# A change to a kernel

A Trainium2 kernel in raw Bass. Each change is traced through the code before it is run; then its result is given, and at the end why.

## The inputs

From the reference program:

~~~python
kernel_name = 'mk_decoder_postln_d2_seqx_r4_9d2732'
~~~

The reference program's inputs, by name, type and shape:

~~~text
x: float32 [4, 512, 256]
ctx_512: float32 [4, 1601, 128]
L0_attn_in_proj_weight: float32 [768, 256]
L0_attn_in_proj_bias: float32 [768]
L0_attn_out_proj_weight: float32 [256, 256]
L0_attn_out_proj_bias: float32 [256]
L0_xattn_Wq: float32 [256, 256]
L0_xattn_bq: float32 [256]
L0_xattn_Wk: float32 [128, 256]
L0_xattn_bk: float32 [256]
L0_xattn_Wv: float32 [128, 256]
L0_xattn_bv: float32 [256]
L0_ffn_w_router: float32 [16, 256]
L0_ffn_gate_up_proj: float32 [16, 256, 1024]
L0_ffn_down_proj: float32 [16, 512, 256]
L0_ffn_w_gate: float32 [512, 256]
L0_ffn_w_up: float32 [512, 256]
L0_ffn_w_down: float32 [256, 512]
L1_attn_wq_w: float32 [256, 256]
L1_attn_wq_b: float32 [256]
L1_attn_wk_w: float32 [256, 256]
L1_attn_wk_b: float32 [256]
L1_attn_wv_w: float32 [256, 256]
L1_attn_wv_b: float32 [256]
L1_attn_wo_w: float32 [256, 256]
L1_attn_wo_b: float32 [256]
L1_xattn_Wq: float32 [256, 256]
L1_xattn_bq: float32 [256]
L1_xattn_Wk: float32 [128, 256]
L1_xattn_bk: float32 [256]
L1_xattn_Wv: float32 [128, 256]
L1_xattn_bv: float32 [256]
L1_xattn_Wo: float32 [256, 256]
L1_xattn_bo: float32 [256]
L1_ffn_Wq: float32 [256, 256]
L1_ffn_routers: float32 [255, 256]
L1_ffn_leaf_keys: float32 [256, 256]
L1_ffn_leaf_values: float32 [256, 256]
L1_ffn_Wout_w: float32 [256, 256]
L1_ffn_Wout_b: float32 [256]
~~~

## The kernel

This version passes the check below. Parts that the changes do not touch are left out, as marked.

~~~python
from contextlib import ExitStack
import numpy as np
import concourse.bass as bass
from concourse import mybir
F32 = mybir.dt.float32
BF16 = mybir.dt.bfloat16
I32 = mybir.dt.int32
ALU = mybir.AluOpType
ACT = mybir.ActivationFunctionType
AX = mybir.AxisListType.X
P = 128
B, L, D = 4, 512, 256
N = B * L
T = N // P
TB = L // P
KD = D // P
# ... lines 17 to 19 left out
E, F = 16, 512
FC = F // P
BANK = 512
EPS = 1e-5
SCALE = HD ** -0.5
G = 4
GROUPS = B * H // G
VW = 32
K_PARTS = (0, 1, 2, 0, 1, 0)
Q_PARTS = (0, 0, 0, 1, 1, 2)
QK_ROWS = HD * len(K_PARTS)
ETILES = (N - E) // P + E
CHUNKS = T // 2
PAIR_TILES = lambda c: [2 * c, 2 * c + 1]
def ctx_rows(kt):
    return min(P, CTX - kt * P)
# ... lines 36 to 48 stand in the diff
        self.ve = sb(name + "_ve", [P, ring, tc], F32)
        self.rstd = sb(name + "_rstd", [P, ring, tc], F32)
        self.s_cT_ps = sem(name + "_cT_ps")
        self.s_cT = sem(name + "_cT")
        self.s_proj = sem(name + "_proj")
        self.s_xb = sem(name + "_xb")
        self.s_r = sem(name + "_r")
        self.s_st = sem(name + "_st")
        self.s_mv = sem(name + "_mv")
        self.s_ve = sem(name + "_ve")
        self.s_rstd = sem(name + "_rstd")
        self.s_xn = sem(name + "_xn")
        self.s_xT_ps = sem(name + "_xT_ps")
        self.s_xT = sem(name + "_xT")
    def ps(self, which, c):
        width = 2 * BANK // self.ring
        at = self.banks[which] * BANK + c % self.ring * width
# ... lines 66 to 69 left out
    def pool_residual(self, pool, c, add):
        x = self.env.x
        for t in self.tiles(c):
            last = pool.tensor_tensor(x[:, t, :], x[:, t, :], add(t), ALU.add)
        last.then_inc(self.s_xb, 1)
    def turn(self, pe, ps, i, src):
        for k in range(KD):
            at = (k * self.tc + i) * P
            last = pe.transpose(ps[:, at:at + P], src[:, k * P:(k + 1) * P], self.env.ident)
        return last
    def pe_in(self, pe, c, nat, ready):
        self.free(pe, self.s_cT, c)
        if self.shared and c > self.behind:
            pe.wait_ge(self.s_xT, c - self.behind)
        for i in range(self.tc):
            ready(i)
            last = self.turn(pe, self.ps(0, c), i, nat(i))
        last.then_inc(self.s_cT_ps, 1)
    def act_in(self, act, c):
        act.wait_ge(self.s_cT_ps, c + 1)
        self.free(act, self.s_proj, c)
        act.activation(self.cT[:, c % self.ring, :, :].rearrange("p k n -> p (k n)"), self.ps(0, c),
                       ACT.Copy).then_inc(self.s_cT, 1)
    def pe_proj(self, pe, c, w, lhs=None):
        if lhs is None:
            pe.wait_ge(self.s_cT, c + 1)
            lhs = lambda i, k: self.cT[:, c % self.ring, k, i * P:(i + 1) * P]
        self.free(pe, self.s_r, c)
        for i in range(self.tc):
            for k in range(self.kc):
                last = pe.matmul(self.ps(1, c)[:, i * D:(i + 1) * D], lhs(i, k), w(k),
                                 start=(k == 0), stop=(k == self.kc - 1))
        last.then_inc(self.s_proj, 1)
    def x_chunk(self, c):
        ts = self.tiles(c)
        return self.env.x[:, ts[0]:ts[-1] + 1:ts[1] - ts[0], :]
    def dve_sum(self, dve, c, biased=True):
        dve.wait_ge(self.s_proj, c + 1)
        if biased:
            dve.wait_ge(self.s_xb, c + 1)
        self.free(dve, self.s_xn, c)
        dve.tensor_tensor(self.r[:, c % self.ring, :, :], self.ps(1, c).rearrange("p (t n) -> p t n", t=self.tc),
                          self.x_chunk(c), ALU.add).then_inc(self.s_r, 1)
    def dve_stats(self, dve, c, ready=None):
        u = c % self.ring
        dve.wait_ge(ready or self.s_r, c + 1)
        for i in range(self.tc):
            dve.bn_stats(self.st[:, u, i, :], self.r[:, u, i, :]).then_inc(self.s_st, 1)
        dve.wait_ge(self.s_st, self.tc * (c + 1))
        for i in range(self.tc):
            last = dve.bn_aggr(self.mv[:, u, i, :], self.st[:, u, i, :])
        last.then_inc(self.s_mv, 1)
        dve.wait_ge(self.s_mv, c + 1)
        dve.tensor_scalar(self.ve[:, u, :], self.mv[:, u, :, 1], EPS, None, ALU.add).then_inc(self.s_ve, 1)
    def pool_rstd(self, pool, c):
        u = c % self.ring
        pool.wait_ge(self.s_ve, c + 1)
        pool.tensor_tensor(self.rstd[:, u, :], self.ve[:, u, :], self.env.mhalf[:, 0:self.tc], ALU.pow).then_inc(self.s_rstd, 1)
    def dve_apply(self, dve, c):
        u = c % self.ring
        dve.wait_ge(self.s_rstd, c + 1)
        for i, t in enumerate(self.tiles(c)):
            last = dve.tensor_scalar(self.env.x[:, t, :], self.r[:, u, i, :], self.mv[:, u, i, 0:1],
                                     self.rstd[:, u, i:i + 1], ALU.subtract, ALU.mult)
        last.then_inc(self.s_xn, 1)
    def dve_norm(self, dve, c):
        self.dve_stats(dve, c)
        self.dve_apply(dve, c)
    def pe_out(self, pe, c):
        pe.wait_ge(self.s_xn, c + 1)
        self.free(pe, self.s_xT, c)
        for i, t in enumerate(self.tiles(c)):
            last = self.turn(pe, self.ps(2, c), i, self.env.x[:, t, :])
        last.then_inc(self.s_xT_ps, 1)
    def act_out(self, act, c):
        act.wait_ge(self.s_xT_ps, c + 1)
        ts = self.tiles(c)
        xT = self.env.xT[:, :, :].rearrange("p k (t n) -> p k t n", n=P)[:, :, ts[0]:ts[-1] + 1:ts[1] - ts[0], :]
        width = self.tc * P
        for k in range(KD):
            last = act.activation(xT[:, k], self.ps(2, c)[:, k * width:(k + 1) * width].rearrange("p (t n) -> p t n", n=P),
                                  ACT.Copy)
        last.then_inc(self.s_xT, 1)
def slot_runs(slots):
    runs = []
    for i, j in enumerate(slots):
# ... lines 156 to 162 left out
class Split:
    def __init__(self, env, c, name, width, bias, dst, slots, ring, rope=None, width_of=None):
        self.env, self.width, self.bias, self.dst, self.rope, self.ring = env, width, bias, dst, rope, ring
        self.width_of = width_of or (lambda n: width)
        self.slots, self.per = slots, len(slot_runs(slots(0)))
        sb, sem = env.alloc(c)
        self.parts = sb(name + "_parts", [P, ring, 3, width], BF16)
        self.rest = sb(name + "_rest", [P, ring, width], F32)
        if rope:
# ... lines 172 to 174 left out
        self.s_full = sem(name + "_full")
# ... lines 176 to 182 left out
    def freed(self, pe, n):
        pe.wait_ge(self.s_rot if self.rope else self.s_rest, n + 1)
    def act_hi(self, act, n, ps):
# ... lines 186 to 188 left out
        if self.rope:
            act.wait_ge(self.s_whole, n + 1)
            act.activation(self.parts[:, u, 0, 0:self.width_of(n)], self.whole[:, u, :], ACT.Copy).then_inc(self.s_hi, 1)
        else:
            act.wait_ge(self.s_full, n + 1)
            act.activation(self.parts[:, u, 0, 0:self.width_of(n)], ps, ACT.Identity, bias=self.bias(n)).then_inc(self.s_hi, 1)
    def act_mid(self, act, n):
        act.wait_ge(self.s_rest, n + 1)
        act.activation(self.parts[:, n % self.ring, 1, 0:self.width_of(n)], self.rest[:, n % self.ring, 0:self.width_of(n)], ACT.Copy).then_inc(self.s_mid, 1)
    def dve_rot(self, dve, n, full, ps_a, ps_b):
        u = n % self.ring
        ba, bb = self.bias(n)
        dve.wait_ge(self.s_full, full)
        if n >= self.ring:
            dve.wait_ge(self.s_whole, n - self.ring + 1)
        dve.scalar_tensor_tensor(self.ta[:, u, :], ps_a, ba, self.rope(n)[0], ALU.add, ALU.mult)
        dve.scalar_tensor_tensor(self.tb[:, u, :], ps_b, bb, self.rope(n)[1], ALU.add, ALU.mult).then_inc(self.s_rot, 1)
    def dve_rest(self, dve, n, ps=None):
        u = n % self.ring
        dve.wait_ge(self.s_hi, n + 1)
        if n >= self.ring:
            dve.wait_ge(self.s_lo, n - self.ring + 1)
        if self.rope:
            dve.tensor_tensor(self.rest[:, u, 0:self.width_of(n)], self.whole[:, u, :], self.parts[:, u, 0, 0:self.width_of(n)],
                              ALU.subtract).then_inc(self.s_rest, 1)
        else:
            dve.scalar_tensor_tensor(self.rest[:, u, 0:self.width_of(n)], ps, self.bias(n), self.parts[:, u, 0, 0:self.width_of(n)],
                                     ALU.add, ALU.subtract).then_inc(self.s_rest, 1)
    def pool_whole(self, pool, n):
        u = n % self.ring
        pool.wait_ge(self.s_rot, n + 1)
        if n >= self.ring:
            pool.wait_ge(self.s_rest, n - self.ring + 1)
        pool.tensor_tensor(self.whole[:, u, :], self.ta[:, u, :], self.tb[:, u, :], ALU.add).then_inc(self.s_whole, 1)
    def pool_lo(self, pool, n):
        u = n % self.ring
        pool.wait_ge(self.s_mid, n + 1)
        pool.tensor_tensor(self.parts[:, u, 2, 0:self.width_of(n)], self.rest[:, u, 0:self.width_of(n)], self.parts[:, u, 1, 0:self.width_of(n)],
                           ALU.subtract).then_inc(self.s_lo, 1)
    def sp_out(self, sp, n):
        sp.wait_ge(self.s_lo, n + 1)
        dst = self.dst(n)
        for s0, slots, j, same in slot_runs(self.slots(n)):
            src = self.parts[:, n % self.ring, j:j + (1 if same else slots), 0:self.width_of(n)]
            if same:
                src = src.to_broadcast([P, slots, self.width_of(n)])
            sp.dma_start(dst[:, s0:s0 + slots, :], src).then_inc(self.s_out[n % self.ring], 16)
    def sp_end(self, sp, blocks):
        for u in range(self.ring):
            sp.wait_ge(self.s_out[u], 16 * self.per * ((blocks - u + self.ring - 1) // self.ring))
class Values:
    def __init__(self, env, c, name, items, bias, dst):
        self.env, self.items, self.bias, self.dst = env, items, bias, dst
        sb, sem = env.alloc(c)
# ... lines 243 to 245 left out
        self.s_full = sem(name + "_vfull")
        self.s_read = sem(name + "_vread")
        self.s_v = sem(name + "_v")
# ... lines 249 to 254 left out
    def pool_init(self, pool):
        v = self.v[:, :, :, :].rearrange("p u k n -> p (u k n)")
        pool.memset(v, 0.0).then_inc(self.s_zero, 1)
        pool.wait_ge(self.s_zero, 1)
        pool.memset(v.rearrange("p (h w) -> p h w", w=VW)[:, :, HD:HD + 1], 1.0).then_inc(self.s_ones, 1)
    def dve_copy(self, dve, n, ps):
        b, kts, rows = self.items[n]
        k = len(kts)
        if n == 0:
            dve.wait_ge(self.s_ones, 1)
        dve.wait_ge(self.s_full, n + 1)
        if n >= 2:
            dve.wait_ge(self.s_out[n % 2], self.sent_before[n])
        out = self.v[0:rows, n % 2, 0:k, :].rearrange("p k (h w) -> p (k h) w", w=VW)[:, :, 0:HD]
        src = ps[0:rows, 0:k * D].rearrange("p (k n) -> p k n", k=k)
        for i in range(k):
            last = dve.tensor_tensor(out[:, i * H:(i + 1) * H, :], src[:, i, :].rearrange("p (h d) -> p h d", d=HD),
                                     self.bias[0:rows, :].rearrange("p (h d) -> p h d", d=HD), ALU.add)
        last.then_inc(self.s_v, 1)
    def act_copy(self, act, n, ps):
# ... lines 275 to 278 left out
        act.wait_ge(self.s_full, n + 1)
# ... lines 280 to 282 left out
        act.activation(out, ps[0:rows, 0:k * D].rearrange("p (h d) -> p h d", d=HD), ACT.Copy).then_inc(self.s_read, 1)
    def pool_bias(self, pool, n):
# ... lines 285 to 289 left out
        last.then_inc(self.s_v, 1)
    def sp_out(self, sp, n):
        b, kts, rows = self.items[n]
        sp.wait_ge(self.s_v, n + 1)
        for i, kt in enumerate(kts):
            sp.dma_start(self.dst[b * G:(b + 1) * G, kt * P:kt * P + rows, :].rearrange("g p n -> p g n"),
                         self.v[0:rows, n % 2, i, :].rearrange("p (g n) -> p g n", g=G)).then_inc(self.s_out[n % 2], 16)
# ... lines 297 to 299 left out
def l0_attn(nc, env):
    w, PS = env.w, env.PS
    W3 = 3 * D
    tiles = lambda c: [s * TB + c for s in range(B)]
# ... lines 304 to 306 left out
    vitems = [(b, kts, ctx_rows(kts[-1])) for b in range(B) for kts in ((0, 1, 2, 3), (4, 5, 6, 7), (8, 9, 10, 11), (12,))]
# ... lines 308 to 310 left out
    with ExitStack() as c_:
        sb, sem = env.alloc(c_)
        tail = Tail(env, c_, "t0", (2, 0, 2), tiles, KD)
# ... lines 314 to 316 left out
        val = Values(env, c_, "xv", vitems, w["x_bv"], env.vx)
# ... lines 318 to 332 left out
        s_xT = [sem(f"ld_xT{c}") for c in range(TB)]
# ... lines 334 to 339 left out
        s_zd = sem("zero_dram", keep=True)
# ... lines 341 to 349 left out
        with nc.Block() as block:
            @block.sync
            def _(sp):
                sp.dma_start(env.cf[:, 0:CF_FIRST], env.d["cf"][:, 0:CF_FIRST]).then_inc(s_const, 16)
                for c in range(TB):
                    for k in range(KD):
                        sp.dma_start(env.xT[:, k, :].rearrange("p (s c n) -> p s c n", s=B, c=TB)[:, :, c, :],
                                     env.d["xT"].rearrange("(k p) (s c n) -> k c p s n", p=P, s=B, c=TB)[k][c]
                                     ).then_inc(s_xT[c], 16)
# ... lines 359 to 371 left out
            def _(pe):
                def project(c, s):
# ... lines 374 to 376 left out
                    if s == 0:
                        pe.wait_ge(s_xT[c], 16 * KD)
                        if c >= 2:
                            pe.wait_ge(tail.s_r, c - 1)
# ... lines 381 to 393 left out
                def pair(p):
# ... lines 395 to 404 left out
                    last.then_inc(keys.s_full, 1)
                    vb, kts, rows = vitems[p]
                    pe.wait_ge(s_c[vb], 16)
                    if p >= 1:
                        pe.wait_ge(val.s_read, p)
# ... lines 410 to 413 left out
                    last.then_inc(val.s_full, 1)
# ... lines 415 to 440 left out
            def _(act):
                for n, (dst, src) in enumerate(env.loads["a"]):
                    act.dma_start(dst, src).then_inc(s_wa if n >= 2 else s_w0, 16)
                for dst, src in env.loads["c"]:
                    act.dma_start(dst, src).then_inc(s_wc, 16)
# ... lines 446 to 454 left out
                def pair(p):
                    if p == 0:
                        act.wait_ge(s_wa, 16 * (len(env.loads["a"]) - 2))
                    keys.act_hi(act, p, K_PS[:, 0:kcut(p)[1] - kcut(p)[0]])
                    val.act_copy(act, p, V_PS)
                    keys.act_mid(act, p)
# ... lines 461 to 485 left out
            def _(pool):
# ... lines 487 to 496 left out
                def pair(p):
                    keys.pool_lo(pool, p)
                    val.pool_bias(pool, p)
# ... lines 500 to 508 left out
            def _(dve):
# ... lines 510 to 514 left out
                def pair(p):
                    keys.dve_rest(dve, p, K_PS[:, 0:kcut(p)[1] - kcut(p)[0]])
# ... lines 517 to 568 left out
                dve.scalar_tensor_tensor(bparts[:, :], brow[:, 1, :], env.ident[0:3, 2:3], brow[:, 0, :],
                                         ALU.mult, ALU.add).then_inc(s_bp, 1)
# ... lines 571 to 573 left out
def l0_xattn(nc, env):
    w, PS = env.w, env.PS
# ... lines 576 to 580 left out
    with ExitStack() as c_:
        sb, sem = env.alloc(c_)
# ... lines 583 to 618 left out
        s_r = sem("c0_r")
# ... lines 620 to 623 left out
        s_xT = sem("c0_xT")
        ROUNDS = ((0, 8), (8, CT))
        SPLIT = BANK // P
        bank = lambda n: PS[:, n * BANK:(n + 1) * BANK]
        with nc.Block() as block:
            @block.sync
            def _(sp):
                full = (CT - 1) * P
                for b in range(B):
                    sp.dma_start(ctx_sb[:, b, 0:CT - 1, :],
                                 env.d["ctx"][b, 0:full, :].rearrange("(k p) n -> p k n", p=P)).then_inc(s_c[b], 16)
                    sp.dma_start(ctx_sb[0:ctx_rows(CT - 1), b, CT - 1, :], env.d["ctx"][b, full:CTX, :]).then_inc(s_c[b], 16)
            @block.tensor
            def _(pe):
# ... lines 638 to 691 left out
                def project(t):
                    pe.wait_ge(s_z, t + 1)
                    if t >= 1:
                        pe.wait_ge(s_xT, t)
# ... lines 696 to 726 left out
            def _(act):
                for n in range(NQ):
                    b, m = divmod(n, KD)
                    act.wait_ge(s_qps, n + 1)
                    act.activation(qT[:, m, b * L:(b + 1) * L], bank(n % 4), ACT.Identity,
                                   bias=w["c0_bq"][:, m:m + 1]).then_inc(s_q, 1)
# ... lines 733 to 743 left out
                for t in range(T + 3):
                    if 1 <= t <= T:
                        turned(t - 1, 0)
                    if t >= 3:
                        act.wait_ge(s_xps, t - 2)
                        act.activation(env.xT[:, :, (t - 3) * P:(t - 2) * P],
                                       O_PS[:, D:2 * D].rearrange("p (k n) -> p k n", k=KD), ACT.Copy).then_inc(s_xT, 1)
# ... lines 751 to 760 left out
            def _(pool):
                for t in range(T):
                    last = pool.tensor_tensor(env.x[:, t, :], env.x[:, t, :], w["c0_bv"], ALU.add)
                last.then_inc(s_xb, 1)
                for t in range(T):
                    pool.wait_ge(s_ve, t + 1)
                    pool.tensor_tensor(rstd[:, :], ve[:, :], env.mhalf[:, 0:1], ALU.pow).then_inc(s_rstd, 1)
            @block.vector
            def _(dve):
# ... lines 770 to 786 left out
                def norm(t):
# ... lines 788 to 792 left out
                    dve.scalar_tensor_tensor(r[:, t % 2, :], O_PS[:, 0:D], rinv[:, t:t + 1], env.x[:, t, :],
                                             ALU.mult, ALU.add).then_inc(s_r, 1)
                    dve.wait_ge(s_r, t + 1)
                    link(dve.bn_stats(st[:, :], r[:, t % 2, :]))
                    link(dve.bn_aggr(mv[:, :], st[:, :]))
                    dve.tensor_scalar(ve[:, :], mv[:, 1:2], EPS, None, ALU.add).then_inc(s_ve, 1)
# ... lines 799 to 801 left out
                for b in range(B):
                    dve.wait_ge(s_fps, b + 1)
                    dve.tensor_copy(qk[:, b * L:(b + 1) * L], bank(4 + b % 2)).then_inc(s_f, 1)
# ... lines 805 to 814 left out
def l0_ffn(nc, env):
    w, PS = env.w, env.PS
    R = 3
    with ExitStack() as c_:
        sb, sem = env.alloc(c_)
        iota, thr, iota32 = env.iota16, env.thr16, env.iota32
        tiles = lambda c: list(range(c * TB, (c + 1) * TB))
        hT = sb("hT", [P, FC, N], F32)
        slot = sb("slot", [P, T], I32)
        xs = sb("xs", [P, T, D], F32)
# ... lines 825 to 836 left out
        s_scat = sem("f_scat", keep=True)
# ... lines 838 to 868 left out
        with ExitStack() as c2:
# ... lines 870 to 888 left out
            with nc.Block() as block:
                @block.sync
                def _(sp):
                    for dst, src in env.loads["1"]:
                        sp.dma_start(dst, src).then_inc(s_l1, 16)
                    sp.wait_ge(s_l1, 16 * len(env.loads["1"]))
# ... lines 895 to 911 left out
                def _(act):
                    for n, (dst, src) in enumerate(env.loads["f"]):
                        act.dma_start(dst, src).then_inc(s_fw if n else s_fr, 16)
                    act.wait_ge(s_top, 1)
                    act.activation(en[:, :], top[:, :], ACT.Exp, scale=-1.0).then_inc(s_ex, 1)
                    for n in range(ROUTE_ITEMS):
                        shared_act(act, n)
                @block.gpsimd
                def _(pool):
                    pool.wait_ge(s_slot, 1)
                    for t in range(T):
                        pool.wait_ge(s_xs, t + 1)
                        pool.indirect_dma_start(out=env.xg, out_offset=bass.IndirectOffsetOnAxis(ap=slot[:, t:t + 1], axis=0),
                                                in_=xs[:, t, :], in_offset=None).then_inc(s_scat, 16)
                    pool.wait_ge(s_scat, 16 * T)
                @block.vector
                def _(dve):
# ... lines 929 to 952 left out
                    for t in range(T):
                        dve.tensor_scalar(xs[:, t, :], env.x[:, t, :], sg[:, t:t + 1], None, ALU.mult).then_inc(s_xs, 1)
# ... lines 955 to 960 left out
                    for n in range(4):
                        a, b, d = n % 2, (n + 1) % 2, 1 << n
                        link(dve.tensor_tensor(cs[:, b, E:2 * E], cs[:, a, E:2 * E], cs[:, a, E - d:2 * E - d], ALU.add))
                    end = cs[:, 0, E:2 * E]
                    link(dve.tensor_tensor(st[:, :], end, nt[:, :], ALU.subtract))
                    link(dve.scalar_tensor_tensor(sbase[:, :], st[:, :], float(P), PS[:, BANK:BANK + E], ALU.mult, ALU.add))
                    link(dve.tensor_tensor(lt[:, :, :], pre[:, 0:T, :], sbase[:, :].unsqueeze(1).to_broadcast([P, T, E]), ALU.add))
                    link(dve.tensor_tensor(lg[:, :, :], lt[:, :, :], oh[:, :, :], ALU.mult))
                    link(dve.tensor_reduce(sf[:, :], lg[:, :, :], AX, ALU.add))
                    dve.tensor_copy(slot[:, :], sf[:, :]).then_inc(s_slot, 1)
                    link(dve.tensor_tensor(le[:, :, :], end[0:1, :].unsqueeze(1).to_broadcast([1, ETILES, E]),
                                           iota32[0:1, :].unsqueeze(2).to_broadcast([1, ETILES, E]), ALU.is_le))
                    link(dve.tensor_reduce(tf[:, :], le[:, :, :], AX, ALU.add))
# ... lines 974 to 977 left out
        with ExitStack() as c2:
            sb2, sem2 = env.alloc(c2)
            wgu = sb2("wgu", [P, R, KD, 2 * F], F32)
            wdn = sb2("wdn", [P, R, FC, D], F32)
# ... lines 982 to 984 left out
            ht = sb2("ht", [P, R, FC, P], F32)
            yt = sb2("yt", [P, R, D], F32)
            s_ldx = [sem2(f"e_ldx{u}") for u in range(R)]
            s_ldw = [sem2(f"e_ldw{u}") for u in range(R)]
            s_ldd = [sem2(f"e_ldd{u}") for u in range(R)]
            s_tps = sem2("e_tps")
            s_t = sem2("e_t")
            s_gu = sem2("e_gu")
            s_g = sem2("e_g")
            s_h = sem2("e_h")
            s_yps = sem2("e_yps")
            s_y = sem2("e_y")
            s_yo = [sem2(f"e_yo{u}", keep=True) for u in range(R)]
# ... lines 998 to 1002 left out
            with nc.Block() as block:
                @block.sync
                def _(sp):
                    expert = lambda j: sp.value_load(table[0:1, bass.ds(j, 1)], min_val=0, max_val=E - 1)
# ... lines 1007 to 1031 left out
                def _(pe):
# ... lines 1033 to 1038 left out
                    def gate_up(j, u, n):
                        pe.wait_ge(s_ldw[u], 16 * (n + 1))
                        pe.wait_ge(s_t, j + 2)
                        for f in range(2 * FC):
# ... lines 1043 to 1046 left out
                    def down(j, u, n):
# ... lines 1048 to 1050 left out
                        for f in range(FC):
                            last = pe.matmul(Y_PS[:, 0:D], ht[:, u, f, :], wdn[:, u, f, :],
                                             start=(f == 0), stop=(f == FC - 1))
# ... lines 1054 to 1117 left out
                            out(j - 1, m, i)
                    for j in range(ROUNDS * R + 1, ETILES):
                        hidden(j, j % R)
                        out(j - 1, (j - 1) % R, (j - 1) // R)
                    out(LAST, LAST % R, LAST // R)
                @block.gpsimd
                def _(pool):
                    def out(j, u):
                        pool.wait_ge(s_y, j + 2)
                        pool.dma_start(env.yg_t[j], yt[:, u, :]).then_inc(s_yo[u], 16)
                    with pool.Fori(0, ETILES // R) as i:
                        for u in range(R):
                            out(i * R + u, u)
                    for j in range(ETILES // R * R, ETILES):
# ... lines 1132 to 1244 stand in the diff
    PS = env.PS
    KT = -(-NK // P)
    R = 3
    STEPS = KT * G
    rows = lambda kt: min(P, NK - kt * P)
    q0 = lambda kt: kt * P if causal else 0
    CUTS = -(-NK // BANK)
    KU = -(-NK // CUTS)
    units = [(h, qt, e) for h in range(G) for qt in range(TB) for e in range(CUTS)]
    keys_of = lambda qt, e: (0, (qt + 1) * P) if causal else (e * KU, min((e + 1) * KU, NK))
    R1 = 4
    U = len(units)
    EARLY = U // 2 + 2 * causal
    M_STEP = (U - EARLY) * STEPS // U + 3
    S1 = STEPS + 1
# ... lines 1260 to 1263 left out
    KLOADS = 1 if causal else len(K_PARTS)
# ... lines 1265 to 1268 left out
    with ExitStack() as c:
        sb, sem = env.alloc(c)
        Kst = sb(name + "_K", [P, R, G, NK], BF16)
        Qst = sb(name + "_Q", [P, R, G, L], BF16)
        Vg = sb(name + "_V", [P, R, KT, G * VW], F32)
        Pr = sb(name + "_P", [P, R, G, L], F32)
# ... lines 1275 to 1281 left out
        s_v = [sem(f"{name}_v{u}") for u in range(R)]
# ... lines 1283 to 1295 left out
        with nc.Block() as block:
            @block.sync
            def _(sp):
                def load_kq(g, u):
# ... lines 1300 to 1302 left out
                    else:
                        for j, part in enumerate(K_PARTS):
                            sp.dma_start(Kst[j:QK_ROWS:len(K_PARTS), u, :, :], kp(g, part)).then_inc(s_k[u], 16)
                def load_v(g, u):
                    full = NK // P
                    sp.dma_start(Vg[:, u, 0:full, :], vp[g][0:full * P, :].rearrange("(k p) n -> p k n", p=P)).then_inc(s_v[u], 16)
                    if full < KT:
                        sp.dma_start(Vg[0:rows(full), u, full, :], vp[g][full * P:NK, :]).then_inc(s_v[u], 16)
# ... lines 1311 to 1334 left out
            def _(pool):
                for u in range(R):
                    pool.memset(Kst[ONE:ONE + 2, u, :, :].rearrange("p h n -> p (h n)"), 1.0).then_inc(s_ones, 1)
            @block.tensor
            def _(pe):
# ... lines 1340 to 1353 left out
                def maxima(g, item):
                    pe.wait_ge(s_mh, g + 1)
                    pe.matmul(ring2(item)[0:2 * COLS, 0:P], mh[:, :, :].rearrange("p e c -> p (e c)"), env.identb,
# ... lines 1357 to 1360 left out
                def score(g, u, kt, h, first):
# ... lines 1362 to 1368 left out
                    w_ = L - q0(kt)
                    last = pe.matmul(o[0:r, 0:w_], Kst[0:ONE + 2, u, h, kt * P:kt * P + r], Qst[0:ONE + 2, u, h, q0(kt):L],
# ... lines 1371 to 1374 left out
                def values(g, u, kt, first):
                    r = rows(kt)
                    if kt == 0:
                        pe.wait_ge(s_v[u], 16 * VLOADS * (first + 1))
                        pe.wait_ge(s_ot, g + 1)
                    pe.wait_ge(s_exp, g * S1 + (2 + pos(g, kt * G + G - 1)))
                    for h in range(G):
                        last = pe.matmul(O_PS[h * VW:(h + 1) * VW, q0(kt):L], Vg[0:r, u, kt, h * VW:(h + 1) * VW],
                                         Pr[0:r, (u * KT + kt) % R, h, 0:L - q0(kt)],
                                         start=(kt == 0), stop=(kt == KT - 1), tile_position=(0, h * VW))
                    last.then_inc(s_pv, 1)
                def group(g, u, first, before, ahead):
                    after = [(1, n) for n in range(EARLY if before else LEAD, U)] * (ahead >= 1)
                    due = [min(len(after), -(-len(after) * (n + 1) // (M_STEP - 3))) for n in range(STEPS)]
                    if ahead >= 2:
                        late = STEPS - (M_STEP - 3)
                        due = [d + max(0, -(-EARLY * (n + 1 - (M_STEP - 3)) // late)) for n, d in enumerate(due)]
# ... lines 1392 to 1422 left out
            def _(act):
                def maxima(item, bank):
                    act.wait_ge(s_2, item + 1)
                    act.activation(mrow[:, :], ring2(bank)[0:2 * COLS, 0:P], ACT.Copy).then_inc(s_exp, 1)
                def output(g):
                    act.wait_ge(s_pv, g * KT + (R + KT))
                    act.activation(OT[:, bass.ds(g, 1), :].rearrange("p g n -> p (g n)"), O_PS, ACT.Copy).then_inc(s_ot, 1)
# ... lines 1430 to 1470 left out
def heads_tail(nc, env, name, OT, wo, bo, queries=False):
    w, PS = env.w, env.PS
    STEPS = CHUNKS + (4 if queries else 3)
    blocks_at = lambda c: range((c - 5) // 2 * KD, (c - 3) // 2 * KD) if queries and c >= 5 and c % 2 else ()
    with ExitStack() as c_:
        sb, sem = env.alloc(c_)
        tail = Tail(env, c_, name, (2, 4, 2), PAIR_TILES, KD, behind=3)
        if queries:
            sp_ = Split(env, c_, "xq", L, lambda n: w["x_bq"][:, n % KD:n % KD + 1],
# ... lines 1480 to 1486 left out
        with nc.Block() as block:
            @block.tensor
            def _(pe):
# ... lines 1490 to 1497 left out
                def query_block(n):
                    b, m = divmod(n, KD)
                    pe.wait_ge(tail.s_xT, TB // 2 * (b + 1))
# ... lines 1501 to 1505 left out
                    last.then_inc(sp_.s_full, 1)
                for c in range(STEPS):
# ... lines 1508 to 1512 left out
                    if 3 <= c < CHUNKS + 3:
                        pe.wait_ge(tail.s_cT, min(c, CHUNKS))
# ... lines 1515 to 1520 left out
            def _(act):
                for c in range(STEPS):
                    for n in blocks_at(c):
                        sp_.act_hi(act, n, Q_PS(n))
                    if 3 <= c < CHUNKS + 3:
                        tail.act_out(act, c - 3)
                    if c < CHUNKS:
                        tail.act_in(act, c)
                    for n in blocks_at(c):
                        sp_.act_mid(act, n)
            @block.gpsimd
            def _(pool):
                for c in range(STEPS):
                    if c < CHUNKS:
                        tail.pool_residual(pool, c, lambda t: bo)
                    if 1 <= c <= CHUNKS:
                        tail.pool_rstd(pool, c - 1)
                    for n in blocks_at(c):
                        sp_.pool_lo(pool, n)
# ... lines 1540 to 1563 left out
                def _(sp):
                    for n in range(B * KD):
                        sp_.sp_out(sp, n)
                    sp_.sp_end(sp, B * KD)
def l1_tree(nc, env):
    w, PS = env.w, env.PS
    M = D
    NG = M - 1
    DEPTH = 8
    TC = 2
    with ExitStack() as c_:
        sb, sem = env.alloc(c_)
        tail = Tail(env, c_, "t5", (2, 4, 6), PAIR_TILES, KD)
# ... lines 1577 to 1582 left out
        s_w = sem("d_w")
# ... lines 1584 to 1588 left out
        with nc.Block() as block:
            @block.tensor
            def _(pe):
# ... lines 1592 to 1597 left out
                pe.wait_ge(s_w, 2)
# ... lines 1599 to 1608 left out
                for c in range(CHUNKS + 1):
                    if c % TC == 0 and c // TC + 1 < B:
                        gates(c // TC + 1)
                    if c >= 1:
                        tail.pe_proj(pe, c - 1, lambda k: lw[:, k, :])
                    if c < CHUNKS:
# ... lines 1615 to 1617 left out
            def _(act):
                act.wait_ge(s_wps, 1)
                act.activation(wr[:, :, 0:NG], PS[:, 0:KD * M].rearrange("p (k n) -> p k n", k=KD)[:, :, 0:NG],
                               ACT.Copy).then_inc(s_w, 1)
                act.wait_ge(s_wps, 2)
                act.activation(lw[:, :, :], PS[:, BANK:BANK + KD * D].rearrange("p (k n) -> p k n", k=KD),
                               ACT.Copy).then_inc(s_w, 1)
                def gates(b):
# ... lines 1626 to 1629 left out
                    for e, sign in enumerate((-1.0, 1.0)):
# ... lines 1631 to 1633 left out
                for c in range(CHUNKS):
# ... lines 1635 to 1638 left out
            def _(pool):
                for c in range(CHUNKS):
                    tail.pool_residual(pool, c, lambda t: w["d_bout"])
                for c in range(CHUNKS):
                    tail.pool_rstd(pool, c)
            @block.vector
            def _(dve):
# ... lines 1646 to 1650 left out
                def leaves(b):
# ... lines 1652 to 1655 left out
                    for level in range(1, DEPTH):
                        n = 1 << level
                        dst = leaf[:, b % 2, :, :] if level == DEPTH - 1 else lp[:, level % 2, :, 0:2 * n]
                        last = dve.tensor_tensor(dst.rearrange("p t (n e) -> p t n e", e=2),
                                                 above.unsqueeze(3).to_broadcast([P, TB, n, 2]),
                                                 og[:, b % 2, :, n - 1:2 * n - 1, :], ALU.mult)
                        above = dst
# ... lines 1663 to 1665 left out
                for c in range(CHUNKS + 2):
                    if c % TC == 0 and c < CHUNKS:
                        leaves(c // TC)
                    if c >= 2:
                        tail.dve_apply(dve, c - 2)
                    if 1 <= c <= CHUNKS:
                        tail.dve_sum(dve, c - 1)
                        tail.dve_stats(dve, c - 1)
            @block.sync
            def _(sp):
                for c in range(CHUNKS):
                    sp.wait_ge(tail.s_xn, c + 1)
                    sp.dma_start(env.d["out"][c * TC * P:(c + 1) * TC * P, :].rearrange("(t p) n -> p t n", p=P),
                                 env.x[:, c * TC:(c + 1) * TC, :]).then_inc(s_out, 16)
                sp.wait_ge(s_out, 16 * CHUNKS)
CF = 5 * P + 2 * E + ETILES + 3 * L
CF_FIRST = 5 * P + 2 * E + ETILES
MATS = {
    "a0_in": (D, 3 * D, "a"), "a0_out": (D, D, "a"), "x_wk": (CD, D, "a"), "x_wv": (CD, D, "a"),
    "c0_wq": (D, D, "c"), "c0_wkT": (D, CD, "c"), "c0_wv": (CD, D, "c"),
    "f_router": (D, E, "f"), "f_wg": (D, F, "f"), "f_wu": (D, F, "f"), "f_wd": (F, D, "f"),
    "s_wq": (D, D, "1"), "s_wk": (D, D, "1"), "s_wv": (D, D, "1"), "s_wo": (D, D, "1"),
# ... lines 1688 to 1690 left out
ROWS = {"a0_bout": "a", "x_bv": "a", "c0_bv": "c", "s_bv": "1", "s_bo": "1", "x_bo": "1", "d_bout": "1"}
COLS = {"x_bk": "a", "c0_bq": "c", "c0_bk": "c", "s_bq": "1", "s_bk": "1", "x_bq": "1"}
def build(nc, d):
    env = Env()
    env.d = d
    with ExitStack() as ctx:
        layer_sems = []
        def alloc(c):
            def sb(name, shape, dt):
                return c.enter_context(nc.sbuf_tensor(name, shape, dt))
            def sem(name, keep=False):
                handle = nc.alloc_semaphore(name)
                if not keep:
                    layer_sems.append(handle)
                return handle
            return sb, sem
        env.alloc = alloc
        sb, sem = alloc(ctx)
        scratch = lambda name, shape, dt: nc.dram_tensor(name, shape, dt, kind="Internal").ap()
        env.kx = scratch("kx", (B * D, 3, CTX), BF16)
        env.qx = scratch("qx", (B * H * QK_ROWS, L), BF16)
        env.vx = scratch("vx", (GROUPS, CTX, G * VW), F32)
        env.ks = scratch("ks", (B * H * QK_ROWS, L), BF16)
        env.qs = scratch("qs", (B * H * QK_ROWS, L), BF16)
        env.vs = scratch("vs", (GROUPS, L, G * VW), F32)
        env.xg = scratch("xg", (ETILES * P, D), F32)
        env.yg = scratch("yg", (ETILES * P, D), F32)
        env.xg_t = env.xg.rearrange("(j p) n -> j p n", p=P)
        env.yg_t = env.yg.rearrange("(j p) n -> j p n", p=P)
        env.gu_t, env.dn_t = d["f_gu"], d["f_dn"]
        psum = ctx.enter_context(nc.psum_tensor("psum", [P, 8 * BANK], F32))
        env.PS = psum[:, :]
        env.x = sb("x_sb", [P, T, D], F32)
        env.xT = sb("xT_sb", [P, KD, N], F32)
        env.cf = sb("cf_sb", [P, CF], F32)
        env.cb = sb("cb_sb", [P, 3 * P], BF16)
        mh = sb("mhalf", [P, TB], F32)
        env.mhalf = mh[:, :]
        at = 0
        parts = []
        for n in (P, P, P, P, P, E, E, ETILES, L, L, L):
            parts.append(env.cf[:, at:at + n])
            at += n
        env.ident, _, _, env.tri, env.ones, env.iota16, env.thr16, env.iota32, env.cos, env.sin, env.sin_neg = parts
        env.identb, env.mask_q, env.mask_k = (env.cb[:, i * P:(i + 1) * P] for i in range(3))
        env.w, env.loads = {}, {"a": [], "c": [], "f": [], "1": []}
        def weights(layer, c):
            sbw, _ = alloc(c)
# ... lines 1739 to 1762 left out
        with ExitStack() as c0:
            sbc, _ = alloc(c0)
# ... lines 1765 to 1767 left out
            with ExitStack() as c1:
                weights("a", c1)
                l0_attn(nc, env)
            l0_xattn(nc, env)
        weights("1", ctx)
        with ExitStack() as c0:
            weights("f", c0)
            l0_ffn(nc, env)
        with nc.Block() as block:
            @block.sync
            def _(sp):
                for handle in layer_sems:
                    sp.sem_clear(handle)
        for handle in layer_sems:
            nc.release_semaphore(handle)
        layer_sems.clear()
# ... lines 1784 to 1790 stand in the diff
            heads_tail(nc, env, "t3", OT, env.w["s_wo"], env.w["s_bo"], queries=True)
            heads_loop(nc, env, "xa", CTX, False, stacks(env.qx), kx_part, env.vx, OT)
            heads_tail(nc, env, "t4", OT, env.w["x_wo"], env.w["x_bo"])
        l1_tree(nc, env)
def constants():
    f = np.zeros((P, CF), np.float32)
    i = np.arange(P)
    at = 0
    def put(a):
        nonlocal at
        f[:, at:at + a.shape[1]] = a
        at += a.shape[1]
    put(np.eye(P, dtype=np.float32))
# ... lines 1804 to 1813 left out
    angle = np.arange(L).astype(np.float32)[None, :] / scale[:, None]
    cos, sin = np.cos(angle).astype(np.float32), np.sin(angle).astype(np.float32)
    for table in (cos, sin, -sin):
        put(np.tile(table, (2 * P // HD, 1)))
    return f
def kernel(**inputs):
    import concourse.bacc as bacc
    from concourse.bass_utils import run_bass_kernel_spmd
    a = {k: np.asarray(v) for k, v in inputs.items()}
# ... lines 1823 to 1826 left out
    arrays = {
        "x": c(a["x"].reshape(N, D)), "xT": c(a["x"].reshape(N, D).T), "ctx": c(a["ctx_512"]),
# ... lines 1829 to 1834 left out
        "f_wg": c(a["L0_ffn_w_gate"].T), "f_wu": c(a["L0_ffn_w_up"].T), "f_wd": c(a["L0_ffn_w_down"].T),
        "s_wq": c(a["L1_attn_wq_w"][:, halves]), "s_bq": cols(a["L1_attn_wq_b"][halves]),
        "s_wk": c(a["L1_attn_wk_w"][:, halves]), "s_bk": cols(a["L1_attn_wk_b"][halves]), "s_wv": c(a["L1_attn_wv_w"]),
        "s_bv": c(a["L1_attn_wv_b"]), "s_wo": c(a["L1_attn_wo_w"]), "s_bo": c(a["L1_attn_wo_b"]),
# ... lines 1839 to 1851 left out
    return r.results[0]["out_0"].reshape(B, L, D)
~~~

## The check

Each version is built for the chip and then run in the instruction-level simulator with its race detector on. The run must end, and the outputs must be finite and agree with the reference within bounds. A version can fail by a data race, a semaphore race, a deadlock, NaN or inf, wrong values, a read of memory that it has not written, or a refusal by the build. The simulator fills memory that was never written with NaN and refuses most reads of bytes that still belong to an earlier tile.

## Change 1, to the kernel above

~~~diff
--- before.py
+++ after.py
@@ -36,13 +36,13 @@
 class Env:
     pass
 class Tail:
-    def __init__(self, env, c, name, banks, tiles, kc, behind=0):
+    def __init__(self, env, c, name, banks, tiles, kc, behind=0, inputs=True):
         self.env, self.tiles, self.kc, self.banks, self.behind = env, tiles, kc, banks, behind
         self.tc = tc = len(tiles(0))
         self.ring = ring = TB // tc
         self.shared = banks[0] == banks[2]
         sb, sem = env.alloc(c)
-        self.cT = sb(name + "_cT", [P, ring, KD, tc * P], F32)
+        self.cT = sb(name + "_cT", [P, ring, KD, tc * P], F32) if inputs else None
         self.r = sb(name + "_r", [P, ring, tc, D], F32)
         self.st = sb(name + "_st", [P, ring, tc, 6], F32)
         self.mv = sb(name + "_mv", [P, ring, tc, 2], F32)
@@ -1132,113 +1132,109 @@
                         out(j, j % R)
                     for u in range(R):
                         pool.wait_ge(s_yo[u], 16 * ((ETILES - u + R - 1) // R))
-        with ExitStack() as c2:
-            _, sem2 = env.alloc(c2)
-            tail = Tail(env, c2, "t2", (0, 2, 4), PAIR_TILES, FC)
-            s_all = sem2("f_all")
-            s_ga = [sem2(f"f_ga{c}", keep=True) for c in range(CHUNKS)]
-            with nc.Block() as block:
-                @block.gpsimd
-                def _(pool):
-                    for t in range(T):
-                        pool.indirect_dma_start(out=xs[:, t, :], out_offset=None, in_=env.yg,
-                                                in_offset=bass.IndirectOffsetOnAxis(ap=slot[:, t:t + 1], axis=0)
-                                                ).then_inc(s_ga[t // 2], 16)
-                    for c in range(CHUNKS):
-                        tail.pool_rstd(pool, c)
-                @block.tensor
-                def _(pe):
-                    for c in range(CHUNKS + 2):
-                        if c < CHUNKS:
-                            tail.pe_proj(pe, c, lambda k: w["f_wd"][:, k, :],
-                                         lambda i, k: hT[:, k, (2 * c + i) * P:(2 * c + i + 1) * P])
-                        if c >= 2:
-                            tail.pe_out(pe, c - 2)
-                @block.scalar
-                def _(act):
-                    for c in range(CHUNKS):
-                        tail.act_out(act, c)
-                @block.vector
-                def _(dve):
-                    for c in range(CHUNKS + 1):
-                        if c < CHUNKS:
-                            u = c % tail.ring
-                            tail.dve_sum(dve, c, biased=False)
-                            dve.wait_ge(tail.s_r, c + 1)
-                            dve.wait_ge(s_ga[c], 16 * 2)
-                            dve.tensor_tensor(tail.r[:, u, :, :], tail.r[:, u, :, :], xs[:, 2 * c:2 * c + 2, :],
-                                              ALU.add).then_inc(s_all, 1)
-                            tail.dve_stats(dve, c, ready=s_all)
-                        if c >= 1:
-                            tail.dve_apply(dve, c - 1)
-def l1_attn_prep(nc, env):
+        combine_and_prepare(nc, env, hT, xs, slot)
+def combine_and_prepare(nc, env, hT, xs, slot):
     w, PS = env.w, env.PS
+    LAG = 4
     blocks = [(b, name, m) for b in range(B) for name in ("q", "k") for m in range(KD)]
-    vitems = [(b, tuple(range(TB)), P) for b in range(B)]
-    with ExitStack() as c:
+    STEPS = LAG + len(blocks) // KD + 1
+    blocks_at = lambda c: range((c - LAG) * KD, (c - LAG + 1) * KD) if 0 <= (c - LAG) * KD < len(blocks) else ()
+    with ExitStack() as c_:
+        _, sem = env.alloc(c_)
+        tail = Tail(env, c_, "t2", (0, 2, 2), PAIR_TILES, FC, inputs=False)
+        s_all = sem("f_all")
+        s_ga = [sem(f"f_ga{c}", keep=True) for c in range(CHUNKS)]
         def bias(n):
             b, name, m = blocks[n]
             return w["s_b" + name][:, m:m + 1], w["s_b" + name][:, 1 - m:2 - m]
         def dst(n):
             b, name, m = blocks[n]
             return (env.qs if name == "q" else env.ks).rearrange("(b p m s) l -> b m p s l", b=B, p=P, m=KD)[b][m]
-        slots = lambda name: Q_PARTS if name == "q" else K_PARTS
-        sp_ = Split(env, c, "sqk", L, bias, dst, lambda n: slots(blocks[n][1]), 4,
-                        rope=lambda n: (env.cos, env.sin_neg if blocks[n][2] == 0 else env.sin))
-        val = Values(env, c, "sv", vitems, w["s_bv"], env.vs)
-        QK = lambda n: PS[:, 2 * (n // 2 % 3) * BANK:2 * (n // 2 % 3 + 1) * BANK]
-        V = PS[:, 6 * BANK:8 * BANK]
-        PER = len(blocks) // B
+        sp_ = Split(env, c_, "sqk", L, bias, dst, lambda n: Q_PARTS if blocks[n][1] == "q" else K_PARTS, 4,
+                    rope=lambda n: (env.cos, env.sin_neg if blocks[n][2] == 0 else env.sin))
+        val = Values(env, c_, "sv", [(b, tuple(range(TB)), P) for b in range(B)], w["s_bv"], env.vs)
+        pair = lambda item: PS[:, (4 + 2 * (item % 2)) * BANK:(6 + 2 * (item % 2)) * BANK]
+        item_of = lambda n: 3 * (n // 4) + n % 4 // KD
+        def item_free(pe, item):
+            b, what = divmod(item - 2, 3)
+            if b >= 0:
+                pe.wait_ge(val.s_v, b + 1) if what == 2 else sp_.freed(pe, 4 * b + KD * what + 1)
         with nc.Block() as block:
+            @block.gpsimd
+            def _(pool):
+                for t in range(T):
+                    pool.indirect_dma_start(out=xs[:, t, :], out_offset=None, in_=env.yg,
+                                            in_offset=bass.IndirectOffsetOnAxis(ap=slot[:, t:t + 1], axis=0)
+                                            ).then_inc(s_ga[t // 2], 16)
+                val.pool_init(pool)
+                for c in range(STEPS):
+                    if c < CHUNKS:
+                        tail.pool_rstd(pool, c)
+                    for n in blocks_at(c):
+                        sp_.pool_whole(pool, n)
+                    for n in blocks_at(c - 1):
+                        sp_.pool_lo(pool, n)
             @block.tensor
             def _(pe):
-                for n, (b, name, m) in enumerate(blocks):
-                    if m == 0 and n >= 6:
-                        sp_.freed(pe, n - 5)
-                    for k in range(KD):
-                        last = pe.matmul(QK(n)[:, m * L:(m + 1) * L], w["s_w" + name][:, k, m * P:(m + 1) * P],
-                                         env.xT[:, k, b * L:(b + 1) * L], start=(k == 0), stop=(k == KD - 1))
-                    last.then_inc(sp_.s_full, 1)
-                    if n % PER == PER - 1:
-                        if b >= 1:
-                            pe.wait_ge(val.s_v, b)
-                        for j in range(TB):
-                            t = b * TB + j
-                            for k in range(KD):
-                                last = pe.matmul(V[:, j * D:(j + 1) * D], env.xT[:, k, t * P:(t + 1) * P],
-                                                 w["s_wv"][:, k, :], start=(k == 0), stop=(k == KD - 1))
-                        last.then_inc(val.s_full, 1)
+                for c in range(STEPS):
+                    if c < CHUNKS:
+                        tail.pe_proj(pe, c, lambda k: w["f_wd"][:, k, :],
+                                     lambda i, k: hT[:, k, (2 * c + i) * P:(2 * c + i + 1) * P])
+                    if 2 <= c < CHUNKS + 2:
+                        tail.pe_out(pe, c - 2)
+                    for n in blocks_at(c):
+                        b, name, m = blocks[n]
+                        if m == 0:
+                            pe.wait_ge(tail.s_xT, TB // 2 * (b + 1))
+                            item_free(pe, item_of(n))
+                        for k in range(KD):
+                            last = pe.matmul(pair(item_of(n))[:, m * L:(m + 1) * L], w["s_w" + name][:, k, m * P:(m + 1) * P],
+                                             env.xT[:, k, b * L:(b + 1) * L], start=(k == 0), stop=(k == KD - 1))
+                        last.then_inc(sp_.s_full, 1)
+                        if n % 4 == 3:
+                            item_free(pe, 3 * b + 2)
+                            for j in range(TB):
+                                t = b * TB + j
+                                for k in range(KD):
+                                    last = pe.matmul(pair(3 * b + 2)[:, j * D:(j + 1) * D], env.xT[:, k, t * P:(t + 1) * P],
+                                                     w["s_wv"][:, k, :], start=(k == 0), stop=(k == KD - 1))
+                            last.then_inc(val.s_full, 1)
             @block.scalar
             def _(act):
-                for n in range(len(blocks) + 1):
-                    if n >= 1:
-                        sp_.act_mid(act, n - 1)
-                    if n < len(blocks):
+                for c in range(STEPS):
+                    if 2 <= c < CHUNKS + 2:
+                        tail.act_out(act, c - 2)
+                    for n in blocks_at(c - 1):
+                        sp_.act_mid(act, n)
+                    for n in blocks_at(c):
                         sp_.act_hi(act, n, None)
             @block.vector
             def _(dve):
-                for n in range(len(blocks) + 1):
-                    if n < len(blocks):
-                        m = n % KD
-                        sp_.dve_rot(dve, n, n - m + KD, QK(n)[:, m * L:(m + 1) * L], QK(n)[:, (1 - m) * L:(2 - m) * L])
-                    if n >= 1:
-                        sp_.dve_rest(dve, n - 1)
-                        if (n - 1) % PER == PER - 1:
-                            val.dve_copy(dve, (n - 1) // PER, V)
-            @block.gpsimd
-            def _(pool):
-                val.pool_init(pool)
-                for n in range(len(blocks) + 2):
-                    if n < len(blocks):
-                        sp_.pool_whole(pool, n)
-                    if n >= 2:
-                        sp_.pool_lo(pool, n - 2)
+                for c in range(STEPS):
+                    if c < CHUNKS:
+                        u = c % tail.ring
+                        tail.dve_sum(dve, c, biased=False)
+                        dve.wait_ge(tail.s_r, c + 1)
+                        dve.wait_ge(s_ga[c], 16 * 2)
+                        dve.tensor_tensor(tail.r[:, u, :, :], tail.r[:, u, :, :], xs[:, 2 * c:2 * c + 2, :],
+                                          ALU.add).then_inc(s_all, 1)
+                        tail.dve_stats(dve, c, ready=s_all)
+                    if 1 <= c <= CHUNKS:
+                        tail.dve_apply(dve, c - 1)
+                    for n in blocks_at(c):
+                        m = blocks[n][2]
+                        ps = pair(item_of(n))
+                        sp_.dve_rot(dve, n, n - m + KD, ps[:, m * L:(m + 1) * L], ps[:, (1 - m) * L:(2 - m) * L])
+                    for n in blocks_at(c - 1):
+                        sp_.dve_rest(dve, n)
+                        if n % 4 == 3:
+                            val.dve_copy(dve, n // 4, pair(3 * (n // 4) + 2))
             @block.sync
             def _(sp):
                 for n in range(len(blocks)):
                     sp_.sp_out(sp, n)
-                    if n % PER == PER - 1:
-                        val.sp_out(sp, n // PER)
+                    if n % 4 == 3:
+                        val.sp_out(sp, n // 4)
                 sp_.sp_end(sp, len(blocks))
                 val.sp_end(sp)
 def heads_loop(nc, env, name, NK, causal, qp, kp, vp, OT):
@@ -1784,7 +1780,6 @@
         stacks = lambda a: lambda g: a.rearrange("(g h r) n -> g r h n", g=GROUPS, r=QK_ROWS)[g]
         kx_part = lambda g, j: env.kx.rearrange("(g h d) j n -> j g d h n", g=GROUPS, d=HD)[j][g]
         with ExitStack() as c1:
-            l1_attn_prep(nc, env)
             sbc, _ = alloc(c1)
             OT = sbc("OT", [P, GROUPS, L], F32)
             heads_loop(nc, env, "sa", L, True, stacks(env.qs), stacks(env.ks), env.vs, OT)
~~~

### Trace

1. The diff, in order.
 - `Tail.__init__` gains `inputs=True`; with `inputs=False`, `cT` becomes None. All other rings and semaphores stay.
 - The combine block of the FFN (tail `"t2"`, banks `(0, 2, 4)`) and the function `l1_attn_prep` are removed. A new `combine_and_prepare` holds both in one Block: tail `"t2"` with banks `(0, 2, 2)`, `Split` `"sqk"`, `Values` `"sv"`, and PSUM pairs at banks 4-5 and 6-7.
 - The five engine programs run one step loop `c in range(STEPS)`. The queue loops index `blocks_at(c)` and `blocks_at(c - 1)`.
 - `build` loses the call to `l1_attn_prep`.

2. Constants. N = 2048, T = 16, CHUNKS = 8, TB = 4, KD = 2. `blocks` has 4·2·2 = 16 entries. STEPS = 4 + 8 + 1 = 13. `blocks_at(c)` gives two blocks for c = 4..11 and is empty otherwise (c = 12 gives 16, which is not below 16). `blocks_at(c - 1)` covers c = 5..12. All 16 blocks are visited in each engine, in the same order.

3. `inputs=False`. Who uses `cT`? `act_in` and the default `lhs` in `pe_proj`. The new code passes its own `lhs`, so `lhs is None` is false and `cT` is never touched. `pe_in` and `act_in` are not called. Harmless.

4. Are the transposed inputs ready for the projections? PE at c = 4 waits `tail.s_xT` for `TB // 2 * (b + 1)` = 2, which chunks 0 and 1 supply at ACT steps 2 and 3. At c = 6, b = 1 needs 4, from ACT steps 4 and 5. At c = 10, b = 3 needs 8, from ACT steps 8 and 9. `pe_out` for those chunks ran at PE steps 8 and 9. No cycle appears there.

5. The item ring. `item_of(n) = 3 * (n // 4) + n % 4 // KD`, so q, k, v of batch b are items 3b, 3b+1, 3b+2, alternating pairs 4-5 and 6-7. Item 2 (v of b = 0) reuses item 0: `divmod(0, 3)` gives `freed(pe, 1)`, so `s_rot >= 2`, both q blocks rotated. Item 3 reuses item 1: `freed(pe, 3)`, `s_rot >= 4`. Item 4 reuses item 2: `val.s_v >= 1`, made by `dve_copy(0)` at DVE step 6, while PE asks at c = 7 (n = 6). Last: item 11 reuses item 9, `freed(pe, 13)`, `s_rot >= 14`. The reuse waits match the readers, and the needed DVE steps do not depend on later PE work.

6. Now the tail's banks. For `PAIR_TILES`, tc = 2 and ring = 2, so in `ps` the line `width = 2 * BANK // self.ring` gives 512 columns, a full bank. `at = self.banks[which] * BANK + c % self.ring * width`. With `(0, 2, 2)`, `ps(1, c)` is bank 2 + c % 2 and `ps(2, c)` is also bank 2 + c % 2. Both uses fill the bank: `pe_proj` writes tc·D = 512 columns, and `turn` writes columns `(k * tc + i) * P`, 0..511. Bank 0-1 serves only `which == 0`, which nothing uses here. In the old block the two were at 2-3 and 4-5.

 Does the `shared` path protect the sharing? `self.shared = banks[0] == banks[2]` is 0 == 2, False, and it acts only in `pe_in`, which is not called. So the waits of `pe_proj`, `pe_out`, `dve_sum` and `act_out` must carry it alone.

7. By hand, PE steps 0 to 2. Step 0: `pe_proj(0)` fills bank 2, `s_proj` = 1. Step 1: `pe_proj(1)` fills bank 3, `s_proj` = 2. Step 2: `pe_proj(2)` calls `self.free(pe, self.s_r, c)`. The body of `free` is left out; from its use it must concern the slot's earlier occupant, chunk 0. The projection of chunk 2 goes to bank 2, `s_proj` = 3. Still in step 2, `pe_out(0)` waits `pe.wait_ge(self.s_xn, c + 1)` with c = 0, so `s_xn >= 1`, and the free of `s_xT` for chunk 0, which has no earlier occupant. It then transposes x tiles 0 and 1 into `ps(2, 0)` = bank 2, over the projection of chunk 2.

 Is the reader of that projection finished? The reader is `dve_sum(2)`, at DVE step 2. DVE step 1 ends with `dve_apply(0)`, which raises `s_xn` to 1; step 2 then begins `dve_sum(2)`, with `dve.wait_ge(self.s_proj, c + 1)` = 3 and a read of `self.ps(1, c)` = bank 2. So `s_xn >= 1` is met before `dve_sum(2)` is issued. PE's transposes and DVE's read are released by the same events and nothing orders them. No wait on `s_r >= 3` stands between `pe_proj(2)` and `pe_out(0)`.

8. Could another wait imply it? PE's blocks start at c = 4, after this point. The `s_r` free of `pe_proj(3)` is after `pe_out(0)` in PE's program. The suspicion stands: a TensorE write and a VectorE read of the same bytes in bank 2, unordered. By the Trainium skill's page on PSUM, two engines on one bank and quadrant at once raise a collision, and the hardware does not arbitrate.

9. A middle trip, c = 5: `pe_proj(5)` writes bank 3, then `pe_out(3)` needs `s_xn >= 4`. `dve_apply(3)` is at DVE step 4, before `dve_sum(5)` at step 5. Same picture. The last trip with both is c = 7: `pe_proj(7)` to bank 3, `pe_out(5)` to bank 3, `s_xn >= 6` from DVE step 6, before `dve_sum(7)`. Six chunks, 2 to 7, are exposed.

10. The reverse side: `pe_proj(4)` writes bank 2 after `pe_out(0)` put transposes there for `act_out(0)`. PE's printed waits between the two are `s_xn >= 2` (for `pe_out(1)`), the free of `s_xT` for chunk 1, and `s_r` for chunks 1 and 2. No printed wait there names the completion of `act_out(0)`; that is a second unordered pair.

11. Remaining places, briefly. Pool: the gathers go first, then `pool_init`, then `pool_rstd(c)`; DVE waits `s_ga[c]` for 32 with two DMAs per chunk, which agrees. `pool_lo(n)` runs a step after `pool_whole(n)`, as `act_mid` and `dve_rest` do; ring 4 with two blocks per step leaves slack. `val.dve_copy` at n % 4 == 3 uses `pair(3b + 2)`, the pair PE wrote. SP order matches. The SBUF total cannot be formed exactly; the expert phase's wgu (24 KiB) and wdn (12 KiB) are gone by then, offsetting much of the Split and Values growth. Which Split and Values semaphores carry `keep` is left out.

12. Weighing. Waits do not cycle, so the run proceeds to PE step 2, where `pe_out(0)` overwrites bank 2 while `dve_sum(2)` may still read it. That is unordered on every schedule, so the race detector should report it before any output is compared. Wrong values would be a consequence if transposes land first. The forecast is a data race on PSUM bank 2.

Verdict before the run: it fails with a data race (chance of passing: 3 in 100).

### Result

The version failed with a data race.

~~~text
PsumBankConflict: PSUM bank conflict (core 0): PE WRITE(psum) and the earlier DVE READ(psum) both use PSUM bank 2, partitions 0-31, and nothing orders them: the earlier instruction is DVE instruction #499 and engine PE is only synchronized with DVE instructions through #498.
Prior Instruction I-4245 : DVE TensorTensor wait:S[t2_xn]>=1 out=[dt.float32@t2_r_set:[[1024, 128], [1, 512]]] in=[dt.float32@psum_set+1024:[[4096, 128], [1, 512]], dt.float32@x_sb_set+1024:[[4096, 128], [1, 512]]] op=AluOpType.add  update:S[t2_r]++1
Current Instruction I-3938 :  PE Matmult wait:S[t2_xn]>=1 out=[dt.float32@psum_set+1024:[[4096, 128], [1, 128]]] in=[dt.float32@cf_sb_set:[[2239, 128], [1, 128]], dt.float32@x_sb_set:[[4096, 128], [1, 128]]] start_tensor_calc=True stop_tensor_calc=True is_transpose=True tile_size=(128, 128) tile_position=(0, 0) 
~~~

## Trying a fix

Step 7 found it: `psum_set+1024` is bank 2, DVE #499 is `dve_sum(2)`, and the PE Matmult waiting `t2_xn` >= 1 is `pe_out(0)`. The two roles need separate banks, which also closes step 10's pair; banks 0-1 stand idle, so moving the projections there needs no new wait.

~~~diff
--- before.py
+++ after.py
@@ -1142,5 +1142,5 @@
     with ExitStack() as c_:
         _, sem = env.alloc(c_)
-        tail = Tail(env, c_, "t2", (0, 2, 2), PAIR_TILES, FC, inputs=False)
+        tail = Tail(env, c_, "t2", (0, 0, 2), PAIR_TILES, FC, inputs=False)
         s_all = sem("f_all")
         s_ga = [sem(f"f_ga{c}", keep=True) for c in range(CHUNKS)]
~~~

Projections alternate over banks 0-1, transposes over 2-3, and the q, k, v pairs keep 4-7. Reuse of the first two is then covered by `s_r` and `s_xT` alone. `shared` stays False and no space total changes. The remaining risk is a fault behind the first one, in the merged `Split` and `Values` loops; their waits and item ring recount without a cycle, so a pass is likely. Chance of passing: 92 in 100.

The patched version passed the check.

The run bears out the cause and the forecast; the patched version was not run on a chip. The patch cures the fault at its source and adds no wait. It gives up no part of the change or its overlap, only the idle banks 0-1. That `s_r` and `s_xT` cover the reuse of these two rings leans on the left-out body of `free`, so it is likely. Banks `(0, 2, 0)` would separate the two uses as well. The try's sentence that the two roles "need separate banks" is too strong: waits could order them in shared banks too, `s_r` for chunk c + 2 before the transposes of chunk c, and `s_xT` for chunk c before the projection of chunk c + 4.

## Why change 1 failed

The deciding rule is in the code and the message: accesses by two engines to one bank and quadrant need an order, and a wait on an earlier instruction of the reader's engine gives none for the read behind it. In the passing kernel `pe_proj` and `pe_out` ran in the same order, but banks `(0, 2, 4)` kept projections in 2-3 and transposes in 4-5.

A chip could be harmed too (not run), if the two accesses overlap in time. The Trainium skill's page on PSUM says a TensorE write and a VectorE read on one bank and quadrant at once raise `PSUM_COLLISION` and give wrong reads. The transpose may also replace the projection before it is read.

The trace in hindsight. The forecast was right and reached the real cause. Steps 6 and 7 decided it.

Step 1 is false at "The five engine programs run one step loop": four do, while SP loops over `range(len(blocks))`.

Steps 7 and 10 lean on the left-out body of `free`; the printed instructions settle it for step 7. Step 10's second pair, `pe_proj(4)` over the transposes that `act_out(0)` reads, is likely but not in the message. The patched version does not have it, since its projections use banks 0-1. Step 11's space remark rests on no full sum; the patched version's pass settles it for the simulator.

To carry over. When a merged phase gives two uses of a PSUM ring the same banks, check for each write that some wait, directly or through a chain of waits, puts it after the last read of the other use. A wait on an earlier instruction of that reader's engine does not by itself cover the read.
